# Residual stack of routed expert FFNs, linear attention and a state-space layer

A Trainium2 kernel in raw Bass, and a series of changes to it. Each change is traced through the code, then its result is given.

The kernel keeps 2048 tokens in x as four blocks of four 128-row tiles and runs six residual phases: four expert FFNs of 24 or 14 hidden chunks, one linear attention and one diagonal state-space phase. The PE multiplies fp16 high and low halves into PSUM, the Activation engine makes the SiLU, most high halves and the exponentials, the DVE makes the products, most low halves, routing and residual sums, Pool computes the reciprocal square roots and the state-space taps, and the sync queue loads and stores. Each engine runs its own instruction stream, and counting semaphores such as gate_done, q_done, h_lo_done and x_done order them. Most chunk buffers come in two halves chosen by par, and most chunk semaphores are started at 2 so that the first waits pass. Transposes, logits and routing for the next block are placed between the chunk slots of the current one.

## The inputs

The reference program's inputs, by name, type and shape:

~~~text
L0_attn_hidden_states: float32 [4, 512, 256]
L0_attn_q_w: float32 [256, 256]
L0_attn_q_b: float32 [256]
L0_attn_k_w: float32 [256, 256]
L0_attn_k_b: float32 [256]
L0_attn_v_w: float32 [256, 256]
L0_attn_v_b: float32 [256]
L0_attn_o_w: float32 [256, 256]
L0_attn_o_b: float32 [256]
L0_ffn_router_w: float32 [32, 256]
L0_ffn_gate_w: float32 [32, 96, 256]
L0_ffn_up_w: float32 [32, 96, 256]
L0_ffn_down_w: float32 [32, 256, 96]
L1_attn_D_param: float32 [256]
L1_attn_log_dt: float32 [256]
L1_attn_A_real_log: float32 [256, 8]
L1_attn_A_imag: float32 [256, 8]
L1_attn_C_re: float32 [256, 8]
L1_attn_C_im: float32 [256, 8]
L1_ffn_gate_w: float32 [8, 256]
L1_ffn_shared_wg: float32 [352, 256]
L1_ffn_shared_wu: float32 [352, 256]
L1_ffn_shared_wd: float32 [256, 352]
L1_ffn_exp_wg: float32 [8, 176, 256]
L1_ffn_exp_wu: float32 [8, 176, 256]
L1_ffn_exp_wd: float32 [8, 256, 176]
~~~

## The kernel

This version passes the check below. Parts that the changes do not touch are left out, as marked.

~~~python
from contextlib import ExitStack, nullcontext
from collections import namedtuple
import numpy as np
import concourse.bass as bass
from concourse import mybir
F32 = mybir.dt.float32
F16 = mybir.dt.float16
ALU = mybir.AluOpType
ACT = mybir.ActivationFunctionType
AXX = mybir.AxisListType.X
P = 128
HID = 256
HC = HID // P
NBLK = 4
BLK = 512
TPB = BLK // P
E0, I0, TOP0 = 32, 96, 4
E1, I1, TOP1, SHARED1 = 8, 176, 2, 352
C0 = E0 * I0 // P
C1 = -(-(E1 * I1 + SHARED1) // P)
R1 = E1 + SHARED1 // I1
WCOLS = HC * P + HC * P + HID
QCHUNKS = 2
LATE = C1 + QCHUNKS
UNIT = 1024
UNITS = LATE * WCOLS // UNIT
HEADS, HD = 16, 16
NS4 = 8
EPS = 1e-5
ATT_EPS = 1e-6
XS = 16.0
WS = 64.0
RS = 256.0
HS = 4.0
XW = 1.0 / (XS * WS)
P_SCALE = HS / (XS * WS * RS)
HALF = 0.5
ROUTE1_SCALE = 2.5
NEVER = -1e30
TAKEN = -3e38
SENT0, SENT1 = 8 - TOP0, 8 - TOP1
LO_ROW = 32
PQB, PDT, PD = 0, 2, 4
PAR, PAI, PCR, PCI = 6, 22, 38, 54
PR0 = 70
PR1 = PR0 + HC * E0
PCOLS = PR1 + HC * E1
Ffn = namedtuple("Ffn", "phase chunks k0 r0 kind late")
def build(nc, x_in, w0_in, late_in, small_in, bias_in, ow_in, sel_in, ident_in, mask_in, out):
    ctx = ExitStack()
    with ctx:
        def sb(name, shape, dt):
            return ctx.enter_context(nc.sbuf_tensor(name, shape, dt))
        def pb(name, shape, dt):
            return ctx.enter_context(nc.psum_tensor(name, shape, dt))
        def sem(name):
            return ctx.enter_context(nc.semaphore(name))
# ... lines 58 to 64 left out
        xT_lo = sb("xT_lo", [P, HC, NBLK, BLK], F16)
        xn = sb("xn", [P, 2, HID], F32)
        wT = sb("wT", [P, 2, BLK], F16)
        ws = [sb("ws0", [P, TPB, P], F16), sb("ws1", [P, TPB, P], F16)]
        diag_hi = sb("diag_hi", [P, NBLK, HC, P], F16)
        diag_lo = sb("diag_lo", [P, NBLK, HC, P], F16)
        o_w = sb("o_w", [P, HC, HID], F32)
        ident = sb("ident", [P, P], F32)
        ident16 = sb("ident16", [P, P], F16)
        mask = sb("mask", [P, P], F32)
        GH = P // HD
        kvz = sb("kvz", [P, 2, P + GH], F32)
        zr = sb("zr", [P, TPB, 2, GH], F32)
        small = sb("small", [P, PCOLS], F32)
        rt_hi = sb("rt_hi", [P, PCOLS - PR0], F16)
        rt_lo = sb("rt_lo", [P, PCOLS - PR0], F16)
        bn = sb("bn", [P, TPB, 6], F32)
        mv = sb("mv", [P, TPB, 2], F32)
        mean = sb("mean", [P, 2, TPB], F32)
        ve = sb("ve", [P, 2, TPB], F32)
        mhalf = sb("mhalf", [P, TPB], F32)
        minus1 = sb("minus1", [P, 16], F32)
        rstd = sb("rstd", [P, 2, TPB], F32)
        lb = [sb("lb0", [P, TPB, E0 + SENT0], F32), sb("lb1", [P, TPB, E1 + SENT1], F32)]
        rb = [sb("rb0", [P, TPB, E0 + SENT0], F32), sb("rb1", [P, TPB, E1 + SENT1], F32)]
# ... lines 90 to 95 left out
        WORK = 5896
# ... lines 97 to 102 left out
        NSTAGE = 2
        STAGE = 3584
# ... lines 105 to 107 left out
        VW = 2 * (P + 1)
# ... lines 109 to 111 left out
        KR = 2048 + TPB * VW
        k_relu = work[:, KR:KR + 512].rearrange("p (s n) -> p s n", s=2)
        QP = KR + 512
# ... lines 115 to 118 left out
        BH = QP + 1536
# ... lines 120 to 127 left out
        def y_tile(t):
            return y_ps[t // 2][:, (t % 2) * HID:(t % 2 + 1) * HID]
# ... lines 130 to 189 left out
        FFNS = [Ffn(0, C0, 0, 0, 0, True), Ffn(2, C0, 4 * C0, 4, 0, False),
                Ffn(3, C1, 8 * C0, 8, 1, False), Ffn(5, C1, 8 * C0 + 4 * C1, 12, 1, False)]
        ATT_PHASE, S4_PHASE = 1, 4
        SHAPE = {0: (4, 1, 2), 1: (2, 2, 1)}
        TCH, RCH = 4, 2
        RSLOT = [2 + SHAPE[kind][0] * TCH for kind in range(2)]
# ... lines 196 to 198 left out
        W_HI, W_LO = (w0_hi, w1_hi), (w0_lo, w1_lo)
        late_hi = w1_hi[:, :, :].rearrange("p c n -> p (c n)")
        late_lo = w1_lo[:, :, :].rearrange("p c n -> p (c n)")
        NEXP, NTOP = (E0, E1), (TOP0, TOP1)
        SEL0 = (0, C0 * P)
        BSEL = (C0 + C1) * P
        RT0 = (0, HC * E0)
        def nxt(b):
            return (b + 1) % NBLK if isinstance(b, int) else (b + 1) & (NBLK - 1)
        def odd(b):
            return b % 2 if isinstance(b, int) else b & 1
        def at(b):
            return b if isinstance(b, int) or b.max_val < NBLK else b & (NBLK - 1)
        def one(ap_index):
            return bass.ds(ap_index, 1)
        def unless_last(eng, b):
            return nullcontext() if isinstance(b, int) else eng.If(b < NBLK - 1)
        def each_block(eng, f, do):
            if f.late:
                do(0, True)
            with eng.Fori(1 if f.late else 0, NBLK) as b:
                do(b, False)
        LEAD = 2
        S = {}
        s_at = [0]
        def s4_array(name, n=16):
            S[name] = work[:, S4_AT + s_at[0]:S4_AT + s_at[0] + n]
            s_at[0] += n
        for nm in ("dt", "kc0", "kc1", "kc2", "kc3"):
            s4_array(nm, HC)
        for nm in ("are", "a", "ang0", "turn", "ang", "th", "sin", "sh", "em1", "ea", "cm1", "cos", "wre", "wim",
                   "ere", "t1", "t2", "inv", "fre", "fim", "cre", "cim", "nre", "nim", "aren", "omt"):
            s4_array(nm)
        s4_array("sum4", HC * 4)
        s4_array("diag", P)
        assert S4_AT + s_at[0] <= WORK
        TILE_BANKS = (misc, wb_ps, gate_ps[0], gate_ps[1])
        PAR_A, PAR_T = 2, 10
        def pe_split3(pe, outs, lhs_hi, lhs_lo, rhs_hi, rhs_lo, start, stop, group=True):
            steps = ((lhs_hi, rhs_hi), (lhs_hi, rhs_lo), (lhs_lo, rhs_hi))
            for n, (a, c) in enumerate(steps):
                last = pe.matmul(outs, a, c, start=start and n == 0, stop=stop and n == 2,
                                 skip_group_check=not group)
            return last
        def pe_inner(pe, outs, f, b, c, col):
            hi, lo = W_HI[f.kind], W_LO[f.kind]
            for hc in range(HC):
                a = col + hc * P
                last = pe_split3(pe, outs, hi[:, one(c), a:a + P], lo[:, one(c), a:a + P],
                                 xT_hi[:, hc, one(at(b)), :], xT_lo[:, hc, one(at(b)), :],
                                 hc == 0, hc == HC - 1)
            return last
        def pe_gate_up(pe, f, b, c, par):
            k = f.k0 + b * f.chunks + c
            pe.wait_ge(silu_done, k + 1)
            pe_inner(pe, gate_ps[par][:, :], f, b, c, 0).then_inc(gate_done, 1)
            pe.wait_ge(p_done, k + 1)
            pe_inner(pe, up_ps[par][:, :], f, b, c, HC * P).then_inc(up_done, 1)
        def pe_spread(pe, f, b, c):
            k = f.k0 + b * f.chunks + c
            pe.wait_ge(q_done, k + 2)
            pe.matmul(wb_ps[:, :], sel[:, bass.ds(c * P + SEL0[f.kind], P)], wT[:, one(odd(b)), :],
                      start=True, stop=True).then_inc(wb_done, 1)
        def pe_down(pe, f, b, c, par, first=False, final=False):
            k = f.k0 + b * f.chunks + c
            hi, lo = W_HI[f.kind], W_LO[f.kind]
            w = 2 * HC * P
            if first:
                pe.wait_ge(x_done, 4 * f.phase + b + 4)
            pe.wait_ge(h_lo_done, k + 3)
            for t in range(TPB):
                last = pe_split3(pe, y_tile(t), h_hi[:, par, t * P:(t + 1) * P],
# ... lines 271 to 273 left out
            last.then_inc(down_done, 1)
        def pe_transposes(pe, blk, t, slot, routes, bank=misc, banks=1):
            n = TPB * blk + t
            pe.wait_ge(xn_done, n + 1)
            if not (isinstance(n, int) and n < banks):
                pe.wait_ge(xT_lo_done, n + (1 - banks))
            if not (isinstance(routes, int) and routes == 0):
                pe.wait_ge(wT_done, routes)
            for hc in range(HC):
                last = pe.transpose(bank[:, hc * P:(hc + 1) * P], xn[:, slot, hc * P:(hc + 1) * P],
                                    ident[:, :])
            last.then_inc(xT_ps, 1)
        def pe_logits(pe, f, b):
            r, e, o = f.r0 + b, NEXP[f.kind], RT0[f.kind]
            pe.wait_ge(xT_lo_done, TPB * (4 * f.phase + b + 1))
            if not (isinstance(r, int) and r == 0):
                pe.wait_ge(wT_done, r)
            for t in range(TPB):
                for hc in range(HC):
                    last = pe_split3(pe, misc[:, t * e:(t + 1) * e],
                                     xT_hi[:, hc, one(at(b)), t * P:(t + 1) * P],
                                     xT_lo[:, hc, one(at(b)), t * P:(t + 1) * P],
                                     rt_hi[:, o + hc * e:o + (hc + 1) * e],
                                     rt_lo[:, o + hc * e:o + (hc + 1) * e], hc == 0, hc == HC - 1)
            last.then_inc(logits_ps, 1)
# ... lines 299 to 303 left out
        def pe_ffn(pe, f):
            ti, tp, ri = SHAPE[f.kind]
            last_c = f.chunks - 1
            def slot(b, c, par, splitting):
                if splitting:
                    pe.wait_ge(w_lo_done, c + 2)
                pe_gate_up(pe, f, b, c + 1, par)
                pe_down(pe, f, b, c - 1, par, first=isinstance(c, int) and c == 1)
                pe_spread(pe, f, b, c + 1)
            def do(b, splitting):
                nb = 4 * f.phase + b + 1
                slot(b, 1, 0, splitting)
                with pe.Fori(0, ti) as i:
                    for j in range(TCH):
                        if j % 2 == 1 and j // 2 < tp:
                            pe_transposes(pe, nb, i * tp + j // 2, j // 2, f.r0 + b + 1)
                        slot(b, i * TCH + (2 + j), (1 + j) % 2, splitting)
                if f.kind == 1:
                    slot(b, RSLOT[1], 1, splitting)
                with unless_last(pe, b):
                    pe_logits(pe, f, b + 1)
                if f.kind == 1:
                    slot(b, RSLOT[1] + 1, 0, splitting)
                else:
                    with pe.Fori(0, ri) as i:
                        for j in range(RCH):
                            slot(b, i * RCH + (RSLOT[0] + j), (1 + j) % 2, splitting)
                slot(b, last_c - 1, 1, splitting)
                with unless_last(pe, b):
                    pe_gate_up(pe, f, b + 1, 0, 0)
                    pe_turn_weights(pe, f, b + 1)
                pe_down(pe, f, b, last_c - 1, 0)
                with unless_last(pe, b):
                    pe.wait_ge(wT_done, f.r0 + b + 2)
                    pe_spread(pe, f, b + 1, 0)
                    pe_gate_up(pe, f, b + 1, 1, 1)
                pe_down(pe, f, b, last_c, 1, final=True)
                with unless_last(pe, b):
                    pe_spread(pe, f, b + 1, 1)
            if f.phase != ATT_PHASE + 1:
                pe_logits(pe, f, 0)
            if f.late:
# ... lines 346 to 357 left out
        ATT = 4 * ATT_PHASE
# ... lines 359 to 385 left out
        Q_BANKS = (up_ps[1], up_ps[0])
        RATIO_BANKS = (up_ps[0], up_ps[1], y_ps[0], y_ps[1])
        TURN_BANKS = (wb_ps, up_ps[0])
# ... lines 389 to 396 left out
        def pe_ratios(pe, b):
            pe.wait_ge(q_pos_done, 2 * b + 2)
            pe.wait_ge(sums_done, b + 1)
            pe.wait_ge(x_done, b + ATT + 4)
            for t in range(TPB):
                for g in range(2):
# ... lines 403 to 440 left out
            last = NBLK - 1
            pe_sums(pe, last)
            pe_logits(pe, f_next, 0)
            pe_ratios(pe, last)
            for t in range(TPB):
                pe_turn_ratios(pe, last, t)
            pe_output(pe, last)
        def pe_s4(pe):
            base = 4 * S4_PHASE
            pe.wait_ge(taps_done, 1)
            for b in range(NBLK):
                pe.wait_ge(xT_lo_done, TPB * (b + base + 1))
                pe.wait_ge(x_done, b + base + 4)
                for t in range(TPB):
                    for hc in range(HC):
                        o = (t % 2) * HID + hc * P
                        for lag in range(b + 1):
                            last = pe_split3(pe, y_ps[t // 2][:, o:o + P],
                                             xT_hi[:, hc, b - lag, t * P:(t + 1) * P],
                                             xT_lo[:, hc, b - lag, t * P:(t + 1) * P],
                                             diag_hi[:, lag, hc, :], diag_lo[:, lag, hc, :],
                                             lag == 0, lag == b)
                    if b < NBLK - 1:
                        pe_transposes(pe, base + b + 1, t, t % 2, 12, TILE_BANKS[t], TPB)
                last.then_inc(s4_ps_done, 1)
            for t in range(TPB):
                pe_transposes(pe, base + NBLK, t, t % 2, 12, TILE_BANKS[t], TPB)
        @block.tensor
        def _(pe):
            pe.wait_ge(ld_const, CONSTS)
            pe.wait_ge(ready, 1)
            for t in range(TPB):
                pe_transposes(pe, 0, t, t % 2, 0, TILE_BANKS[t], TPB)
            pe_ffn(pe, FFNS[0])
            pe.wait_ge(w_lo_done, C0 + UNITS)
            pe_attention(pe, FFNS[1])
            pe_ffn(pe, FFNS[1])
            pe_ffn(pe, FFNS[2])
            pe_s4(pe)
            pe_ffn(pe, FFNS[3])
        def act_silu(a, f, b, c, par):
            k = f.k0 + b * f.chunks + c
            a.wait_ge(gate_done, k + 1)
            a.wait_ge(p_done, k + 1)
            a.activation(silu[:, par, :], gate_ps[par][:, :], ACT.Silu, scale=XW).then_inc(silu_done, 1)
        def act_h_hi(a, f, b, c, par):
            k = f.k0 + b * f.chunks + c
            a.wait_ge(q_done, k + 3)
            a.wait_ge(down_done, k + 1)
            a.activation(h_hi[:, par, :], qbuf[:, par, :], ACT.Copy).then_inc(h_hi_done, 1)
        def act_chunk(a, f, b, c, par):
            act_silu(a, f, b, c, par)
            act_h_hi(a, f, b, c, par)
        def act_xT_hi(a, blk, dst, t, bank=misc):
            n = TPB * blk + t
            a.wait_ge(xT_ps, n + 1)
            a.activation(xT_hi[:, :, one(dst), bass.ds(t * P, P)].rearrange("p h o n -> p h (o n)"),
                         bank[:, 0:HID].rearrange("p (h n) -> p h n", h=HC), ACT.Copy).then_inc(xT_hi_done, 1)
        def act_route_exp(a, f, b):
            a.wait_ge(shifted, f.r0 + b + 1)
            if f.kind == 0:
                a.activation(ex[:, :, :], wf[:, :, :], ACT.Exp).then_inc(expd, 1)
            else:
                a.activation(ex[:, :, 0:E1], lb[1][:, :, 0:E1], ACT.Exp, scale=-1.0).then_inc(expd, 1)
        def act_weights_T(a, f, b):
            a.wait_ge(wT_ps, f.r0 + b + 1)
            a.activation(wT[:, one(odd(b)), :], misc16[:, 0:BLK], ACT.Copy).then_inc(wT_done, 1)
        def act_weights_hi(a, n, s):
            a.wait_ge(ld_w[s], (n - s) * (16 // NSTAGE) + 16)
            a.activation(w0_hi[:, one(n), :], stage[:, s, :], ACT.Copy, scale=WS).then_inc(w_hi_done, 1)
        def act_late(a, n):
            a.wait_ge(ld_late, n * 16 + 16)
            a.activation(late_hi[:, bass.ds(n * UNIT, UNIT)], stage_late, ACT.Copy,
                         scale=WS).then_inc(w_hi_done, 1)
        def act_ffn(a, f):
            ti, tp, ri = SHAPE[f.kind]
            def do(b, splitting):
                nb = 4 * f.phase + b + 1
                def slot(c, par, split=True):
                    if splitting and split:
                        act_weights_hi(a, c + LEAD, 1 - par)
                    act_chunk(a, f, b, c + 1, par)
                slot(1, 0)
                with a.Fori(0, ti) as i:
                    for j in range(TCH):
                        if j == 2:
                            act_xT_hi(a, nb, nxt(b), i * tp)
                        slot(i * TCH + (2 + j), (1 + j) % 2)
                    if tp == 2:
                        act_xT_hi(a, nb, nxt(b), i * tp + 1)
                    if f.late and not splitting:
                        act_late(a, b * ti + i - ti)
                if f.kind == 1:
                    slot(RSLOT[1], 1)
                with unless_last(a, b):
                    act_route_exp(a, f, b + 1)
                if f.kind == 1:
                    slot(RSLOT[1] + 1, 0)
                else:
                    with a.Fori(0, ri) as i:
                        for j in range(RCH):
                            slot(i * RCH + (RSLOT[0] + j), (1 + j) % 2)
                slot(f.chunks - 2, 1, False)
                with unless_last(a, b):
                    act_silu(a, f, b + 1, 0, 0)
                    act_weights_T(a, f, b + 1)
                    act_h_hi(a, f, b + 1, 0, 0)
                    act_chunk(a, f, b + 1, 1, 1)
            if f.late:
                act_weights_hi(a, 0, 0)
                act_weights_hi(a, 1, 1)
            if f.phase != ATT_PHASE + 1:
                act_route_exp(a, f, 0)
            if f.late:
# ... lines 555 to 561 left out
        def act_project_kv(a, b, tiles):
            for t in tiles:
# ... lines 564 to 572 left out
                a.activation(v_sb[:, t, :].rearrange("p (g n) -> p g n", g=2)[:, :, 0:P],
                             bank[:, HID:2 * HID].rearrange("p (g n) -> p g n", g=2), ACT.Copy,
                             scale=XW).then_inc(k_exp, 1)
                act_xT_hi(a, b + (ATT + 1), nxt(b), t)
        def act_project_q(a, b):
            for m in range(HC):
# ... lines 579 to 581 left out
                if not (isinstance(b, int) and b + m == 0):
                    a.wait_ge(q_pos_done, 2 * b + m)
                a.activation(q_relu, Q_BANKS[m][:, :], ACT.Relu, scale=XW, bias=bias).then_inc(q_exp, 1)
        def act_turned(a, b, tiles):
            for t in tiles:
# ... lines 587 to 608 left out
        def _(a):
            for s in (silu_done, h_hi_done):
                a.sem_inc(s, 2)
            a.sem_inc(o_ps_done, 1)
            a.wait_ge(ld_const, CONSTS)
            a.activation(S["dt"], small[:, PDT:PDT + HC], ACT.Exp).then_inc(par_act, 1)
            a.activation(S["are"], small[:, PAR:PAR + 16], ACT.Exp).then_inc(par_act, 1)
            a.wait_ge(par_pool, PAR_A)
            a.activation(S["th"], S["a"], ACT.Tanh, scale=0.5).then_inc(par_act, 1)
            a.wait_ge(par_pool, PAR_T)
            a.activation(S["sin"], S["ang"], ACT.Sin).then_inc(par_act, 1)
            a.activation(S["sh"], S["ang"], ACT.Sin, scale=0.5).then_inc(par_act, 1)
            for t in range(TPB):
                act_xT_hi(a, 0, 0, t, TILE_BANKS[t])
            act_ffn(a, FFNS[0])
            act_attention(a, FFNS[1])
            act_ffn(a, FFNS[1])
            act_ffn(a, FFNS[2])
            act_s4(a)
            act_ffn(a, FFNS[3])
        class Chain:
            def __init__(self, eng, s, base):
                self.eng, self.s, self.n = eng, s, base
            def step(self, ins):
                ins.then_inc(self.s, 1)
                self.n = self.n + 1
            def then(self, ins):
                self.step(ins)
                self.eng.wait_ge(self.s, self.n)
            def then_alone(self, ins):
                self.then(ins)
                self.eng.sem_inc(waited, 1)
        def dve_stats(v, blk, src):
            ch = Chain(v, stats, blk * 4)
            if not (isinstance(blk, int) and blk == 0):
                v.wait_ge(x_done, blk + 1)
            for t in range(TPB):
                ins = v.bn_stats(bn[:, t, :], x[:, one(src * TPB + t), :])
            ch.then_alone(ins)
            for t in range(TPB):
                ins = v.bn_aggr(mv[:, t, :], bn[:, t, :])
            ch.then(ins)
            ch.step(v.tensor_copy(mean[:, one(odd(blk)), :], mv[:, :, 0].unsqueeze(1)))
            ch.step(v.tensor_scalar(ve[:, one(odd(blk)), :], mv[:, :, 1].unsqueeze(1), EPS, 1.0 / (XS * XS), ALU.add,
                                  ALU.mult))
        def dve_normalise(v, blk, src, t, slot, slots=2):
            n = TPB * blk + t
            v.wait_ge(rstd_done, blk + 1)
# ... lines 657 to 660 left out
            v.tensor_scalar(xn[:, slot, :], x[:, one(src * TPB + t), :], mean_flat[:, one(odd(blk) * TPB + t)],
                            rstd_flat[:, one(odd(blk) * TPB + t)], ALU.subtract, ALU.mult).then_inc(xn_done, 1)
        def dve_xT_lo(v, blk, dst, t, bank=misc):
            n = TPB * blk + t
            v.wait_ge(xT_hi_done, n + 1)
            sl = (slice(None), slice(None), one(dst), bass.ds(t * P, P))
            v.tensor_tensor(xT_lo[sl].rearrange("p h o n -> p h (o n)"),
                            bank[:, 0:HID].rearrange("p (h n) -> p h n", h=HC),
                            xT_hi[sl].rearrange("p h o n -> p h (o n)"),
                            ALU.subtract).then_inc(xT_lo_done, 1)
        def dve_tiles(v, blk, src, banks=(misc,) * TPB):
            dve_normalise(v, blk, src, 0, 0)
            for t in range(TPB):
                if t + 1 < TPB:
                    dve_normalise(v, blk, src, t + 1, (t + 1) % 2)
                dve_xT_lo(v, blk, src, t, banks[t])
        def route_steps(kind):
            return 7 if kind == 0 else 9
        def dve_route_choose(v, f, b):
# ... lines 680 to 688 left out
            if kind == 0:
                v.tensor_tensor(wf[:, :, :], lb[0][:, :, 0:e],
                                m8[:, :, 0:1].to_broadcast([P, TPB, e]), ALU.subtract).then_inc(shifted, 1)
            else:
                v.tensor_scalar(m8[:, :, 6:8], m8[:, :, 6:8], 1.0, None, ALU.mult).then_inc(shifted, 1)
            ch.then_alone(v.tensor_copy(top[kind][:, :, 0:k], m8[:, :, 0:k]))
            for t in range(TPB):
                ins = v.match_replace(rb[kind][:, t, :], top[kind][:, t, :], lb[kind][:, t, :], TAKEN)
            ch.step(ins)
        def dve_route_weigh(v, f, b):
# ... lines 699 to 708 left out
            ch.then(v.scalar_tensor_tensor(w, rb[kind][:, :, 0:e], TAKEN, prob, ALU.is_equal, ALU.mult))
            ch.then(v.tensor_reduce(rsum[:, :], w, AXX, ALU.add))
            if kind == 1:
                v.tensor_scalar(rsum[:, :], rsum[:, :], 1e-20, None, ALU.add).then_inc(y_tmp, 1)
                v.wait_ge(y_tmp, rl + 1)
            ch.then(v.reciprocal(rrec[:, :], rsum[:, :]))
            scale = RS * HALF * (1.0 if kind == 0 else ROUTE1_SCALE)
            if not (isinstance(b, int) and f.r0 + b == 0):
                v.wait_ge(wT_ps, f.r0 + b)
            v.tensor_tensor(w, w, rrec[:, :].unsqueeze(2).to_broadcast([P, TPB, e]), ALU.mult).then_inc(
                w_ready, 1)
            v.wait_ge(w_ready, 2 * (f.r0 + b) + 1)
            v.tensor_scalar(ws[kind][:, :, 0:e], w, scale, None, ALU.mult).then_inc(w_ready, 1)
            v.wait_ge(w_ready, 2 * (f.r0 + b) + 2)
            v.scalar_tensor_tensor(ws[kind][:, :, LO_ROW:LO_ROW + e], w, scale, ws[kind][:, :, 0:e],
                                   ALU.mult, ALU.subtract).then_inc(ws_done, 1)
        def dve_chunk(v, f, b, c, par):
            k = f.k0 + b * f.chunks + c
            v.wait_ge(silu_done, k + 3)
            v.wait_ge(up_done, k + 1)
            v.scalar_tensor_tensor(pbuf, up_ps[par][:, :], P_SCALE, silu[:, par, :], ALU.mult,
                                   ALU.mult).then_inc(p_done, 1)
            v.wait_ge(p_done, k + 3)
            v.wait_ge(wb_done, k + 1)
            v.wait_ge(h_hi_done, k + 1)
            v.tensor_tensor(qbuf[:, par, :], pbuf, wb_ps[:, :], ALU.mult).then_inc(q_done, 1)
            v.wait_ge(h_hi_done, k + 3)
            v.tensor_tensor(h_lo[:, par, :], qbuf[:, par, :], h_hi[:, par, :],
                            ALU.subtract).then_inc(h_lo_done, 1)
        def dve_add_y(v, phase, b, scale):
            for m in range(2):
                xs = x[:, bass.ds(b * TPB + 2 * m, 2), :].rearrange("p t n -> p (t n)")
                ins = v.scalar_tensor_tensor(xs, y_ps[m][:, :], scale, xs, ALU.mult, ALU.add)
            ins.then_inc(x_done, 1)
        def dve_weights_lo(v, n, s):
            v.wait_ge(w_hi_done, n + 1)
            v.scalar_tensor_tensor(w0_lo[:, one(n), :], stage[:, s, :], WS, w0_hi[:, one(n), :],
                                   ALU.mult, ALU.subtract).then_inc(w_lo_done, 1)
        def dve_late(v, n):
            v.wait_ge(w_hi_done, n + (C0 + 1))
            at_n = bass.ds(n * UNIT, UNIT)
            v.scalar_tensor_tensor(late_lo[:, at_n], stage_late, WS, late_hi[:, at_n],
                                   ALU.mult, ALU.subtract).then_inc(w_lo_done, 1)
        def dve_ffn(v, f):
            ti, tp, ri = SHAPE[f.kind]
            def do(b, splitting):
                nb = 4 * f.phase + b + 1
                def slot(c, par, split=True):
                    if splitting and split:
                        dve_weights_lo(v, c + LEAD, 1 - par)
                    dve_chunk(v, f, b, c + 1, par)
                if f.late:
                    v.wait_ge(ld_x1 if splitting else ld_x23, 16)
                dve_stats(v, nb, nxt(b))
                slot(1, 0)
                with v.Fori(0, ti) as i:
                    for j in range(TCH):
                        if j < tp:
                            dve_normalise(v, nb, nxt(b), i * tp + j, j, tp)
                        if j == 2:
                            dve_xT_lo(v, nb, nxt(b), i * tp)
                        slot(i * TCH + (2 + j), (1 + j) % 2)
                    if tp == 2:
                        dve_xT_lo(v, nb, nxt(b), i * tp + 1)
                    if f.late and not splitting:
                        dve_late(v, b * ti + i - ti)
                if f.kind == 1:
                    slot(RSLOT[1], 1)
                with unless_last(v, b):
                    dve_route_choose(v, f, b + 1)
                if f.kind == 1:
                    slot(RSLOT[1] + 1, 0)
                else:
                    with v.Fori(0, ri) as i:
                        for j in range(RCH):
                            slot(i * RCH + (RSLOT[0] + j), (1 + j) % 2)
                with unless_last(v, b):
                    dve_route_weigh(v, f, b + 1)
                slot(f.chunks - 2, 1, False)
                with unless_last(v, b):
                    dve_chunk(v, f, b + 1, 0, 0)
                v.wait_ge(down_done, f.k0 + b * f.chunks + (f.chunks + 2))
                dve_add_y(v, f.phase, b, 1.0 / (HS * WS))
                with unless_last(v, b):
                    dve_chunk(v, f, b + 1, 1, 1)
            if f.late:
                dve_weights_lo(v, 0, 0)
                dve_weights_lo(v, 1, 1)
            if f.phase != ATT_PHASE + 1:
                dve_route_choose(v, f, 0)
            if f.late:
                dve_weights_lo(v, 2, 0)
            if f.phase != ATT_PHASE + 1:
                dve_route_weigh(v, f, 0)
            dve_chunk(v, f, 0, 0, 0)
            dve_chunk(v, f, 0, 1, 1)
            each_block(v, f, do)
        def dve_project_kv(v, b, tiles):
# ... lines 807 to 810 left out
            for t in tiles:
                n = TPB * b + t
                v.wait_ge(k_exp, n + 1)
                v.scalar_tensor_tensor(k_pos[:, t, :], k_pos[:, t, :], 1.0, k_relu[:, t % 2, :],
                                       ALU.min, ALU.add).then_inc(k_done, 1)
                dve_xT_lo(v, blk, nxt(b), t)
                if t + 2 < TPB:
                    dve_normalise(v, blk, nxt(b), t + 2, t % 2)
        def dve_project_q(v, b):
            for m in range(HC):
                v.wait_ge(q_exp, 2 * b + m + 1)
                v.scalar_tensor_tensor(q_pos[:, m, :], q_pos[:, m, :], 1.0, q_relu, ALU.min,
                                       ALU.add).then_inc(q_pos_done, 1)
        def dve_sums(v, b):
            v.wait_ge(sums_ps, b + 1)
            w = P + 1
            heads = mask[:, :].rearrange("p (h d) -> p h d", d=HD)[:, :, 0]
            v.tensor_tensor(kvz[:, 0, 0:P], wb_ps[:, 0:P], mask[:, :], ALU.mult)
            v.tensor_scalar(kvz[:, 0, P:], heads, wb_ps[:, P:w], None, ALU.mult)
            v.tensor_tensor(kvz[:, 1, 0:P], wb_ps[:, w + 1:2 * w], mask[:, :], ALU.mult)
            v.tensor_scalar(kvz[:, 1, P:], heads, wb_ps[:, w:w + 1], None,
                            ALU.mult).then_inc(sums_done, 1)
        def dve_ratios(v, b):
            for t in range(TPB):
                n = TPB * b + t
                ps = RATIO_BANKS[t][:, 0:2 * (P + GH)].rearrange("p (g n) -> p g n", g=2)
                v.wait_ge(ratio_ps, n + 1)
                v.tensor_scalar(zr[:, t, :, :], ps[:, :, P:], ATT_EPS, None, ALU.add).then_inc(den_inv, 1)
                v.wait_ge(den_inv, 2 * n + 1)
                v.reciprocal(zr[:, t, :, :], zr[:, t, :, :]).then_inc(den_inv, 1)
                v.wait_ge(den_inv, 2 * n + 2)
                if t >= 2:
                    v.wait_ge(attn_ps, n - 1)
                for g in range(2):
                    ins = v.tensor_tensor(
                        ratio[:, t % 2, g * P:(g + 1) * P].rearrange("p (h d) -> p h d", d=HD),
                        ps[:, g, 0:P].rearrange("p (h d) -> p h d", d=HD),
                        zr[:, t, g, :].unsqueeze(2).to_broadcast([P, GH, HD]), ALU.mult)
                ins.then_inc(ratio_done, 1)
        def dve_output(v, b):
            v.wait_ge(o_ps_done, b + 2)
            dve_add_y(v, ATT_PHASE, b, 1.0)
        def dve_attention(v, f_next):
            v.wait_ge(ld_att, 48)
            v.wait_ge(taps_done, 1)
            v.tensor_copy(bias16[:, :], bias_raw).then_inc(bias_ready0, 1)
            v.wait_ge(bias_ready0, 1)
            v.tensor_tensor(bias16[LO_ROW:2 * LO_ROW, :], bias_raw[LO_ROW:2 * LO_ROW, :],
                            bias16[LO_ROW:2 * LO_ROW, :], ALU.subtract)
            for t in range(TPB):
                ins = v.memset(v_sb[:, t, P:P + 1], 1.0)
            ins.then_inc(bias_ready, 1)
            dve_stats(v, ATT + 1, 1)
            dve_project_kv(v, 0, range(TPB))
            dve_project_q(v, 0)
            with v.Fori(0, NBLK - 1) as b:
                dve_stats(v, b + (ATT + 2), nxt(b + 1))
                dve_sums(v, b)
                dve_project_kv(v, b + 1, (0, 1))
                dve_ratios(v, b)
                dve_project_kv(v, b + 1, (2, 3))
                dve_project_q(v, b + 1)
                dve_output(v, b)
            last = NBLK - 1
            dve_sums(v, last)
            dve_route_choose(v, f_next, 0)
            dve_ratios(v, last)
            dve_route_weigh(v, f_next, 0)
            dve_output(v, last)
        def dve_s4(v):
            base = 4 * S4_PHASE
            def add(b):
                v.wait_ge(s4_ps_done, b + 1)
                dve_add_y(v, S4_PHASE, b, XW)
# ... lines 885 to 892 left out
        def _(v):
            for s in (p_done, q_done, h_lo_done):
                v.sem_inc(s, 2)
            v.sem_inc(down_done, 2)
            ch = Chain(v, dve_init, 0)
            for s in range(2):
                ch.step(v.memset(ws[s][:, :, :].bitcast(F32), 0.0))
            ch.step(v.memset(sel[64:P, :].bitcast(F32), 0.0))
            ch.step(v.memset(mhalf[:, :], -0.5))
            for s, (e, k) in enumerate(((E0, TOP0), (E1, TOP1))):
                ch.step(v.memset(lb[s][:, :, e:e + 8 - k], NEVER))
                ch.step(v.memset(top[s][:, :, k:8], NEVER))
            v.wait_ge(dve_init, ch.n)
            ch.step(v.memset(ws[1][:, :, E1:R1], RS * HALF))
            v.wait_ge(ld_const, CONSTS)
            ch.step(v.tensor_copy(ident16[:, :], ident[:, :]))
            ch.then(v.tensor_scalar(rt_hi[:, :], small[:, PR0:PCOLS], WS, None, ALU.mult))
            ch.then(v.scalar_tensor_tensor(rt_lo[:, :], small[:, PR0:PCOLS], WS, rt_hi[:, :], ALU.mult,
                                           ALU.subtract))
            v.sem_inc(ready, 1)
            v.wait_ge(ld_x0, 16)
            dve_stats(v, 0, 0)
            dve_tiles(v, 0, 0, TILE_BANKS)
            v.sem_inc(x_done, NBLK)
            dve_ffn(v, FFNS[0])
            dve_attention(v, FFNS[1])
            dve_ffn(v, FFNS[1])
            dve_ffn(v, FFNS[2])
            dve_s4(v)
            dve_ffn(v, FFNS[3])
        def pool_s4_angles(v):
            ch = Chain(v, par_pool, 0)
            tt = v.tensor_tensor
            v.wait_ge(par_act, 2)
            dtb = S["dt"].unsqueeze(2).to_broadcast([P, HC, NS4])
            ch.then(v.tensor_scalar(S["aren"], S["are"], -1.0, None, ALU.mult))
            ch.then(tt(per_state(S["a"]), per_state(S["aren"]), dtb, ALU.mult))
            assert ch.n == PAR_A
# ... lines 931 to 943 left out
        def pool_s4_taps(v):
            ch = Chain(v, par_pool, PAR_T)
            tt = v.tensor_tensor
            ai = small[:, PAI:PAI + 16]
            def inverse(ap):
                ch.then(tt(ap, ap, minus1[:, :], ALU.pow))
            v.wait_ge(par_act, 5)
            ch.then(v.tensor_scalar(S["omt"], S["th"], -1.0, 1.0, ALU.mult, ALU.add))
            inverse(S["omt"])
            ch.then(v.tensor_scalar(S["t1"], S["th"], 2.0, None, ALU.mult))
            ch.then(tt(S["em1"], S["t1"], S["omt"], ALU.mult))
            ch.then(v.tensor_scalar(S["ea"], S["em1"], 1.0, None, ALU.add))
            ch.then(v.tensor_scalar(S["t1"], S["sh"], -2.0, None, ALU.mult))
            ch.then(tt(S["cm1"], S["t1"], S["sh"], ALU.mult))
            ch.then(v.tensor_scalar(S["cos"], S["cm1"], 1.0, None, ALU.add))
            ch.then(tt(S["wre"], S["ea"], S["cos"], ALU.mult))
            ch.then(tt(S["wim"], S["ea"], S["sin"], ALU.mult))
            ch.then(tt(S["t1"], S["em1"], S["cos"], ALU.mult))
            ch.then(tt(S["ere"], S["t1"], S["cm1"], ALU.add))
            def product(re, im, are, aim, bre, bim):
                ch.then(tt(S["t1"], aim, bim, ALU.mult))
                ch.then(tt(S["t2"], are, bre, ALU.mult))
                ch.then(tt(re, S["t2"], S["t1"], ALU.subtract))
                ch.then(tt(S["t1"], are, bim, ALU.mult))
                ch.then(tt(S["t2"], aim, bre, ALU.mult))
                ch.then(tt(im, S["t2"], S["t1"], ALU.add))
            ch.then(tt(S["t1"], S["aren"], S["aren"], ALU.mult))
            ch.then(tt(S["t2"], ai, ai, ALU.mult))
            ch.then(tt(S["inv"], S["t1"], S["t2"], ALU.add))
            inverse(S["inv"])
            ch.then(v.tensor_scalar(S["nim"], ai, -1.0, None, ALU.mult))
            product(S["fre"], S["fim"], S["ere"], S["wim"], S["aren"], S["nim"])
            ch.then(tt(S["fre"], S["fre"], S["inv"], ALU.mult))
            ch.then(tt(S["fim"], S["fim"], S["inv"], ALU.mult))
            product(S["cre"], S["cim"], small[:, PCR:PCR + 16], small[:, PCI:PCI + 16], S["fre"], S["fim"])
            for lag in range(NBLK):
                kc = S[f"kc{lag}"]
                terms, halves = per_state(S["cre"]), S["sum4"].rearrange("p (h n) -> p h n", h=HC)
                ch.then(tt(halves[:, :, 0:4], terms[:, :, 0:4], terms[:, :, 4:8], ALU.add))
                ch.then(tt(halves[:, :, 0:2], halves[:, :, 0:2], halves[:, :, 2:4], ALU.add))
                ch.then(tt(kc.unsqueeze(2), halves[:, :, 0:1], halves[:, :, 1:2], ALU.add))
                ch.then(v.tensor_scalar(kc, kc, 2.0 * WS, None, ALU.mult))
                if lag == 0:
                    ch.then(v.tensor_scalar(S["t1"][:, 0:HC], small[:, PD:PD + HC], WS, None, ALU.mult))
                    ch.then(tt(kc, kc, S["t1"][:, 0:HC], ALU.add))
                for hc in range(HC):
                    ch.then(v.tensor_scalar(S["diag"], ident[:, :], kc[:, hc:hc + 1], None, ALU.mult))
                    ch.then(v.tensor_copy(diag_hi[:, lag, hc, :], S["diag"]))
                    ch.then(tt(diag_lo[:, lag, hc, :], S["diag"], diag_hi[:, lag, hc, :], ALU.subtract))
                if lag < NBLK - 1:
                    product(S["nre"], S["nim"], S["cre"], S["cim"], S["wre"], S["wim"])
                    ch.then(v.tensor_copy(S["cre"], S["nre"]))
                    ch.then(v.tensor_copy(S["cim"], S["nim"]))
            v.sem_inc(taps_done, 1)
        @block.gpsimd
        def _(pool):
            def rsqrt(blk):
                pool.wait_ge(stats, 4 * blk + 4)
                pool.tensor_tensor(rstd[:, one(odd(blk)), :], ve[:, one(odd(blk)), :], mhalf[:, :].unsqueeze(1), ALU.pow).then_inc(rstd_done, 1)
            pool.memset(minus1[:, :], -1.0)
            pool.wait_ge(ld_const, CONSTS)
            pool_s4_angles(pool)
            pool.wait_ge(dve_init, 8)
            rsqrt(0)
            rsqrt(1)
            pool_s4_taps(pool)
            with pool.Fori(2, NBLK * 6 + 1) as i:
                rsqrt(i)
        @block.sync
        def _(sp):
            sp.dma_start(small[:, :], small_in).then_inc(ld_const, 16)
            sp.dma_start(x[:, 0:TPB, :], x_in[:, 0:TPB, :]).then_inc(ld_x0, 16)
            sp.dma_start(ident[:, :], ident_in).then_inc(ld_const, 16)
            for s in range(NSTAGE):
                sp.dma_start(stage[:, s, :], w0_in[s]).then_inc(ld_w[s], 16)
            sp.dma_start(sel[0:64, :], sel_in).then_inc(ld_sel, 16)
            sp.dma_start(x[:, TPB:2 * TPB, :], x_in[:, TPB:2 * TPB, :]).then_inc(ld_x1, 16)
            with sp.Fori(1, C0 // NSTAGE) as i:
                for s in range(NSTAGE):
                    n = i * NSTAGE + s
                    sp.wait_ge(w_lo_done, n + (1 - NSTAGE))
                    sp.dma_start(stage[:, s, :], w0_in[one(n)].rearrange("o p n -> (o p) n")).then_inc(
                        ld_w[s], 16)
            sp.dma_start(x[:, 2 * TPB:, :], x_in[:, 2 * TPB:, :]).then_inc(ld_x23, 16)
            sp.dma_start(o_w[:, :, :], ow_in).then_inc(ld_att, 16)
            sp.dma_start(mask[:, :], mask_in).then_inc(ld_att, 16)
            with sp.Fori(0, UNITS) as n:
                sp.wait_ge(w_lo_done, n + C0)
                sp.dma_start(stage_late, late_in[one(n)].rearrange("o p n -> (o p) n")).then_inc(
                    ld_late, 16)
            sp.wait_ge(w_lo_done, C0 + UNITS)
            sp.dma_start(bias_raw, bias_in.to_broadcast([64, 768])).then_inc(ld_att, 16)
            base = 4 * 5 + 4
            with sp.Fori(0, NBLK) as b:
                sp.wait_ge(x_done, b + base + 1)
                sp.dma_start(out[:, bass.ds(b * TPB, TPB), :], x[:, bass.ds(b * TPB, TPB), :]).then_inc(
                    stored, 16)
            sp.wait_ge(stored, 16 * NBLK)
CONSTS = 32
def kernel(**inputs):
# ... lines 1044 to 1056 left out
    def rows(w):
        return w.reshape(-1, w.shape[-1])
# ... lines 1059 to 1091 left out
    d = {n: nc.dram_tensor(f"{n}_dram", arrays[f"{n}_dram"].shape,
                           _mybir.dt.from_np(arrays[f"{n}_dram"].dtype), kind="ExternalInput").ap()
         for n in given}
    out = nc.dram_tensor("out_0_dram", (P, NBLK * TPB, HID), F32, kind="ExternalOutput").ap()
# ... lines 1096 to 1100 left out
~~~

## The check

Each version is built for the chip and then run in the instruction-level simulator with its race detector on. The run must end, and the outputs must be finite and agree with the reference within bounds. A version can fail by a data race (a PSUM bank conflict among them), a semaphore race, a deadlock, NaN or inf, wrong values, a read of memory that it has not written, or a refusal by the build. The simulator fills memory that was never written with NaN and refuses most reads of bytes that still belong to an earlier tile.

## Change 1, to the kernel above

~~~diff
--- before.py
+++ after.py
@@ -722,7 +722,11 @@
             v.wait_ge(w_ready, 2 * (f.r0 + b) + 2)
             v.scalar_tensor_tensor(ws[kind][:, :, LO_ROW:LO_ROW + e], w, scale, ws[kind][:, :, 0:e],
                                    ALU.mult, ALU.subtract).then_inc(ws_done, 1)
-        def dve_chunk(v, f, b, c, par):
+        def dve_h_lo(v, f, b, c, par):
+            v.wait_ge(h_hi_done, f.k0 + b * f.chunks + c + 3)
+            v.tensor_tensor(h_lo[:, par, :], qbuf[:, par, :], h_hi[:, par, :],
+                            ALU.subtract).then_inc(h_lo_done, 1)
+        def dve_chunk(v, f, b, c, par, lo=True):
             k = f.k0 + b * f.chunks + c
             v.wait_ge(silu_done, k + 3)
             v.wait_ge(up_done, k + 1)
@@ -732,13 +736,12 @@
             v.wait_ge(wb_done, k + 1)
             v.wait_ge(h_hi_done, k + 1)
             v.tensor_tensor(qbuf[:, par, :], pbuf, wb_ps[:, :], ALU.mult).then_inc(q_done, 1)
-            v.wait_ge(h_hi_done, k + 3)
-            v.tensor_tensor(h_lo[:, par, :], qbuf[:, par, :], h_hi[:, par, :],
-                            ALU.subtract).then_inc(h_lo_done, 1)
-        def dve_add_y(v, phase, b, scale):
+            if lo:
+                dve_h_lo(v, f, b, c - 1, 1 - par)
+        def dve_add_y(v, phase, b, scale, banks=y_ps):
             for m in range(2):
                 xs = x[:, bass.ds(b * TPB + 2 * m, 2), :].rearrange("p t n -> p (t n)")
-                ins = v.scalar_tensor_tensor(xs, y_ps[m][:, :], scale, xs, ALU.mult, ALU.add)
+                ins = v.scalar_tensor_tensor(xs, banks[m][:, :], scale, xs, ALU.mult, ALU.add)
             ins.then_inc(x_done, 1)
         def dve_weights_lo(v, n, s):
             v.wait_ge(w_hi_done, n + 1)
~~~

The subtraction that fills h_lo moves into dve_h_lo, which dve_chunk now calls by default for the preceding chunk after writing qbuf, and dve_add_y gains a banks argument. Two things are to be checked: whether h_lo_done at k + 3 means that chunk k's h_lo is written before pe_down reads it, and whether each FFN's first and last chunks each get exactly one dve_h_lo on written qbuf and h_hi.

`for s in (p_done, q_done, h_lo_done):` starts h_lo_done at 2. The first call, `dve_chunk(v, f, 0, 0, 0)` of FFNS[0], has k = 0 and ends in `dve_h_lo(v, f, b, c - 1, 1 - par)` with c - 1 = -1. That increment makes the count 3, which is what `pe_down` of chunk 0 waits for, while chunk 0's own subtraction sits in the call for chunk 1. The count runs one chunk ahead of the data, so the PE may read h_lo before it is written.

For the first chunk, the inner wait asks for h_hi_done at 0 - 1 + 3 = 2. `for s in (silu_done, h_hi_done):` has already added 2, so it passes without any `act_h_hi`. The DVE has just written `qbuf[:, 0, :]`; half 1 is written by the following call, `dve_chunk(v, f, 0, 1, 1)`. With par 1 the subtraction reads `qbuf[:, 1, :]`, which no chunk has written yet. The early `pe_down` is released only by this subtraction's own increment, so the unwritten read is met first.

Verdict: it reads memory that it has not written, or goes out of bounds.

Result: the version read memory that it had not written, or went out of bounds.

~~~text
RuntimeError: Attempt to read data for sbuf tensor work (id: 47) accessed memory that's uninitialized
~~~

## Change 2, to the kernel above

~~~diff
--- before.py
+++ after.py
@@ -232,6 +232,7 @@
         s4_array("sum4", HC * 4)
         s4_array("diag", P)
         assert S4_AT + s_at[0] <= WORK
+        S4_Y = (y_ps, up_ps)
         TILE_BANKS = (misc, wb_ps, gate_ps[0], gate_ps[1])
         PAR_A, PAR_T = 2, 10
         def pe_split3(pe, outs, lhs_hi, lhs_lo, rhs_hi, rhs_lo, start, stop, group=True):
@@ -318,16 +319,11 @@
                         if j % 2 == 1 and j // 2 < tp:
                             pe_transposes(pe, nb, i * tp + j // 2, j // 2, f.r0 + b + 1)
                         slot(b, i * TCH + (2 + j), (1 + j) % 2, splitting)
-                if f.kind == 1:
-                    slot(b, RSLOT[1], 1, splitting)
+                slot(b, 2 + ti * TCH, 1, splitting)
                 with unless_last(pe, b):
                     pe_logits(pe, f, b + 1)
-                if f.kind == 1:
-                    slot(b, RSLOT[1] + 1, 0, splitting)
-                else:
-                    with pe.Fori(0, ri) as i:
-                        for j in range(RCH):
-                            slot(b, i * RCH + (RSLOT[0] + j), (1 + j) % 2, splitting)
+                for c in range(3 + ti * TCH, last_c - 1):
+                    slot(b, c, (c + 1) % 2, splitting)
                 slot(b, last_c - 1, 1, splitting)
                 with unless_last(pe, b):
                     pe_gate_up(pe, f, b + 1, 0, 0)
@@ -450,7 +446,7 @@
             pe.wait_ge(taps_done, 1)
             for b in range(NBLK):
                 pe.wait_ge(xT_lo_done, TPB * (b + base + 1))
-                pe.wait_ge(x_done, b + base + 4)
+                pe.wait_ge(x_done, b + base + (3 if b else 4))
                 for t in range(TPB):
                     for hc in range(HC):
                         o = (t % 2) * HID + hc * P
~~~

In pe_ffn one slot now precedes pe_logits for both kinds and the rest are unrolled, S4_Y is defined, and pe_s4 waits for one x_done fewer after block 0. Two things are to be checked: whether dve_s4 has finished reading a block's y_ps before pe_s4 writes the next block there, and whether the slot ahead of pe_logits needs nothing that dve_ffn produces only after dve_route_choose.

x_done starts from `v.sem_inc(x_done, NBLK)`, 4, and each phase adds 4, so it stands at 20 after phases 0 to 3. With base = 16, `add(0)` raises it to 21. The version it starts from asks for 1 + 16 + 4 = 21 ahead of block 1; the new line asks for 1 + 16 + 3 = 20, true before `add(0)` begins. The other wait there, xT_lo_done at 72, counts subtractions that read TILE_BANKS, not y_ps; their transposes stand inside block 0's loop, so it is no stand-in for `add(0)`. After block 0 raises s4_ps_done, the PE therefore goes on to block 1's tile 0 in `y_ps[t // 2][:, o:o + P]` while `dve_add_y` reads `y_ps[0]` for block 0. Both use one bank over all 128 partitions, which the Trainium skill's PSUM page calls a collision; the sum may also be overwritten at lag 0.

For kind 0 the slot ahead of `pe_logits` has c = 18. Its spread needs q_done 21, chunk 18, and its down needs h_lo_done 20, chunk 17. The DVE makes both by its slot 17, ahead of `dve_route_choose`, so this place holds. The y_ps reuse is a data race.

Verdict: it fails with a data race.

Result: the version failed with a data race.

~~~text
PsumBankConflict: PSUM bank conflict (core 0): DVE READ(y_ps0) and the earlier PE WRITE(y_ps0) both use PSUM bank 5, partitions 0-31, and nothing orders them: the earlier instruction is PE instruction #7020 and engine DVE is only synchronized with PE instructions through #7008. Two engines may not access one 2048-byte PSUM bank within the same 32-partition quadrant at the same time, reads included and whether or not their bytes overlap (here partitions 0-127 on PE and 0-127 on DVE): the bank is one single-ported RAM per partition and the hardware does not arbitrate. On trn2 the NEFF runs to completion and NRT reports TRAINIUM_NC_ERROR_TYPE_PSUM_COLLISION (NRT_EXEC_COMPLETED_WITH_ERR, code 1004), a colliding read can return corrupted data and a colliding Activation or DVE write is mostly dropped; measured for every pairing of a PE write, an Activation read or write and a DVE read or write in one block, clean across quadrants and across banks. Order the two with a semaphore wait, or put them on different banks. (neuron-cc's scheduler fences such pairs, in a pass concourse does not run; Tile serializes the accesses to each PSUM bank.)
[cut]
~~~

## Change 3, to the kernel above

~~~diff
--- before.py
+++ after.py
@@ -530,16 +530,11 @@
                         act_xT_hi(a, nb, nxt(b), i * tp + 1)
                     if f.late and not splitting:
                         act_late(a, b * ti + i - ti)
-                if f.kind == 1:
-                    slot(RSLOT[1], 1)
+                slot(2 + ti * TCH, 1)
                 with unless_last(a, b):
                     act_route_exp(a, f, b + 1)
-                if f.kind == 1:
-                    slot(RSLOT[1] + 1, 0)
-                else:
-                    with a.Fori(0, ri) as i:
-                        for j in range(RCH):
-                            slot(i * RCH + (RSLOT[0] + j), (1 + j) % 2)
+                for c in range(3 + ti * TCH, f.chunks - 2):
+                    slot(c, (c + 1) % 2)
                 slot(f.chunks - 2, 1, False)
                 with unless_last(a, b):
                     act_silu(a, f, b + 1, 0, 0)
@@ -722,7 +717,11 @@
             v.wait_ge(w_ready, 2 * (f.r0 + b) + 2)
             v.scalar_tensor_tensor(ws[kind][:, :, LO_ROW:LO_ROW + e], w, scale, ws[kind][:, :, 0:e],
                                    ALU.mult, ALU.subtract).then_inc(ws_done, 1)
-        def dve_chunk(v, f, b, c, par):
+        def dve_h_lo(v, f, b, c, par):
+            v.wait_ge(h_hi_done, f.k0 + b * f.chunks + c + 3)
+            v.tensor_tensor(h_lo[:, par, :], qbuf[:, par, :], h_hi[:, par, :],
+                            ALU.subtract).then_inc(h_lo_done, 1)
+        def dve_chunk(v, f, b, c, par, lo=True):
             k = f.k0 + b * f.chunks + c
             v.wait_ge(silu_done, k + 3)
             v.wait_ge(up_done, k + 1)
~~~

In act_ffn one slot now precedes act_route_exp for both kinds and the remaining slots are unrolled, while dve_h_lo and a lo argument of dve_chunk are added. Two things are to be checked: whether act_chunk ahead of act_route_exp waits for nothing that itself needs expd, and whether the new slots cover the same chunks with the same par and stage halves as pe_ffn and dve_ffn.

For kind 0 the moved slot is 2 + 4 * 4 = 18, which runs `act_chunk` for chunk 19. Counted in block 0 of FFNS[0], it needs gate_done 20 and down_done 20 from PE slot 18. That slot follows `pe_logits`, which waits for xT_lo_done and for the current block's wT_done, already given. It needs q_done 22, chunk 19, which DVE slot 18 makes after `dve_route_choose` and ahead of `dve_route_weigh`. While splitting, `act_weights_hi` for n = 20 needs the load released by w_lo_done 19, reached in DVE slot 16, and itself supplies the w_hi_done 21 that DVE slot 18 wants. None of these waits on expd, so the circle stays open.

After `act_route_exp`, `range(3 + ti * TCH, f.chunks - 2)` gives 19, 20, 21 with par 0, 1, 0, and slot 18 has par 1: the pairs of `(1 + j) % 2` in `pe_ffn` and `dve_ffn`. The stage halves 1 - par are 0, 1, 0, 1 for n = 20 to 23. For kind 1 the slots are 10 and 11, with par 1 and 0, around the same call. `dve_chunk` keeps its own h_lo subtraction, and lo occurs nowhere in its body.

Verdict: it passes the check.

Result: the version passed the check.

## Change 4, to the kernel above

~~~diff
--- before.py
+++ after.py
@@ -912,8 +912,10 @@
             v.sem_inc(ready, 1)
             v.wait_ge(ld_x0, 16)
             dve_stats(v, 0, 0)
+            v.sem_inc(x_done, NBLK)
             dve_tiles(v, 0, 0, TILE_BANKS)
-            v.sem_inc(x_done, NBLK)
+            v.wait_ge(ld_x1, 16)
+            dve_stats(v, 1, 1)
             dve_ffn(v, FFNS[0])
             dve_attention(v, FFNS[1])
             dve_ffn(v, FFNS[1])
@@ -1007,7 +1009,7 @@
             rsqrt(0)
             rsqrt(1)
             pool_s4_taps(pool)
-            with pool.Fori(2, NBLK * 6 + 1) as i:
+            with pool.Fori(2, NBLK * 6 + 2) as i:
                 rsqrt(i)
         @block.sync
         def _(sp):
@@ -1024,7 +1026,6 @@
                     sp.wait_ge(w_lo_done, n + (1 - NSTAGE))
                     sp.dma_start(stage[:, s, :], w0_in[one(n)].rearrange("o p n -> (o p) n")).then_inc(
                         ld_w[s], 16)
-            sp.dma_start(x[:, 2 * TPB:, :], x_in[:, 2 * TPB:, :]).then_inc(ld_x23, 16)
             sp.dma_start(o_w[:, :, :], ow_in).then_inc(ld_att, 16)
             sp.dma_start(mask[:, :], mask_in).then_inc(ld_att, 16)
             with sp.Fori(0, UNITS) as n:
~~~

The x_done increment moves ahead of dve_tiles, dve_stats for block 1 is called before dve_ffn, the rsqrt loop gains an iteration, and the sync queue's load of x from 2 * TPB onward is removed. Two things are to be checked: whether ld_x23 reaches 16 with that part of x loaded before dve_ffn needs it, and whether dve_stats runs once per block so that stats matches rsqrt's waits.

`dve_ffn` still has `v.wait_ge(ld_x1 if splitting else ld_x23, 16)`. The deleted sync line loaded `x[:, 2 * TPB:, :]` and carried `.then_inc(ld_x23, 16)`. Phase 0's blocks 1 to 3 are left waiting for a load that the sync queue does not issue. Block 0 has splitting True and waits for ld_x1, so the DVE first runs the whole of block 0, and another fault lies there.

`dve_stats` adds 4 to stats per call: one each after `bn_stats` and `bn_aggr`, one for mean, one for ve. Block 0 takes it to 4, and the new `dve_stats(v, 1, 1)` takes it to 8. Then `do(0, True)` has nb = 1 and `nxt(0)` = 1, so `dve_stats(v, nb, nxt(b))` runs for block 1 again. `Chain(v, stats, blk * 4)` starts at 4 once more, and `ch.then_alone(ins)` waits for 5. The first run had already waited for 6, so this wait passes without the new `bn_stats` having finished. `bn_aggr` reads bn[:, 0, :] with nothing ordering it after that write: a data race on bn.

Verdict: it fails with a data race.

Result: the version failed with a data race.

~~~text
RaceCondition: Single-core race (core 0)
READ(bn) without proper synchronization with prior op WRITE(bn) which is DVE instruction #67, but this READ is only synchronized with DVE instructions through #65.
Prior Instruction I-6610 : DVE BNStats wait:S[x_done]>=2 out=[dt.float32@bn_set:[[24, 128], [1, 6]]] in=[dt.float32@x_set+1024:[[4096, 128], [1, 256]]] 
Current Instruction I-6616 : DVE BNStatsAggregate out=[dt.float32@mv_set:[[8, 128], [1, 2]]] in=[dt.float32@bn_set:[[24, 128], [1, 6]]] 
~~~

## Change 5, to the kernel above

~~~diff
--- before.py
+++ after.py
@@ -232,6 +232,7 @@
         s4_array("sum4", HC * 4)
         s4_array("diag", P)
         assert S4_AT + s_at[0] <= WORK
+        S4_Y = (y_ps, up_ps)
         TILE_BANKS = (misc, wb_ps, gate_ps[0], gate_ps[1])
         PAR_A, PAR_T = 2, 10
         def pe_split3(pe, outs, lhs_hi, lhs_lo, rhs_hi, rhs_lo, start, stop, group=True):
@@ -318,16 +319,11 @@
                         if j % 2 == 1 and j // 2 < tp:
                             pe_transposes(pe, nb, i * tp + j // 2, j // 2, f.r0 + b + 1)
                         slot(b, i * TCH + (2 + j), (1 + j) % 2, splitting)
-                if f.kind == 1:
-                    slot(b, RSLOT[1], 1, splitting)
+                slot(b, 2 + ti * TCH, 1, splitting)
                 with unless_last(pe, b):
                     pe_logits(pe, f, b + 1)
-                if f.kind == 1:
-                    slot(b, RSLOT[1] + 1, 0, splitting)
-                else:
-                    with pe.Fori(0, ri) as i:
-                        for j in range(RCH):
-                            slot(b, i * RCH + (RSLOT[0] + j), (1 + j) % 2, splitting)
+                for c in range(3 + ti * TCH, last_c - 1):
+                    slot(b, c, (c + 1) % 2, splitting)
                 slot(b, last_c - 1, 1, splitting)
                 with unless_last(pe, b):
                     pe_gate_up(pe, f, b + 1, 0, 0)
~~~

In pe_ffn one slot now precedes pe_logits for both kinds, the remaining slots are unrolled in a Python loop, and an S4_Y tuple is defined. Two things are to be checked: whether the slot ahead of pe_logits waits for nothing that dve_ffn or act_ffn produces only after logits_ps, and whether the new slots cover every chunk once with the par that act_ffn and dve_ffn use.

For kind 0 the slot ahead of `pe_logits` is 2 + 4 * 4 = 18. Counted in block 0 of FFNS[0], `pe_gate_up` of chunk 19 needs silu_done 20 and p_done 20; both start at 2, so that is chunk 17. `pe_down` of chunk 17 needs h_lo_done 20, chunk 17 again, and `pe_spread` of chunk 19 needs q_done 21, chunk 18. While splitting, w_lo_done 20 is index 19. The DVE's slot c makes chunk c + 1 and weight c + 2, so its slot 17, ahead of `dve_route_choose`, gives chunk 18 and index 19. The Activation engine's slot 17 gives chunk 18 ahead of `act_route_exp`. Everything the slot needs therefore comes without logits_ps.

With last_c = 23, `range(3 + ti * TCH, last_c - 1)` gives 19, 20, 21 with par 0, 1, 0 after slot 18 with par 1. The loops of `act_ffn` and `dve_ffn` start at RSLOT[0] = 18 with `(1 + j) % 2`: 18 to 21 with par 1, 0, 1, 0. For kind 1, 2 + 2 * 4 = 10 is RSLOT[1], the range holds only 11 with par 0, and slot 12 follows. Each chunk is met once with matching halves, and S4_Y only names existing banks.

Verdict: it passes the check.

Result: the version passed the check.
